# A change to a kernel

A Trainium2 kernel in raw Bass. Each change is traced through the code before it is run; then its result is given, and at the end why.

## The inputs

The reference program's inputs, by name, type and shape:

~~~text
x: float32 [8, 512, 512]
condB_theta: float32 [8]
condB_phi: float32 [8]
itok_B_34_63: int32 [8]
fside_Bx16xSxS_0: float32 [8, 16, 512, 512]
itok_B_0_15: int32 [8]
condB_dt: float32 [8]
mask_Bx1xSxS_bk0: bool [8, 1, 512, 512]
L1_cond_W_ada: float32 [512, 1024]
L1_cond_b_ada: float32 [1024]
L1_cond_Wq: float32 [512, 512]
L1_cond_bq: float32 [512]
L1_cond_Wk: float32 [512, 512]
L1_cond_bk: float32 [512]
L1_cond_Wv: float32 [512, 512]
L1_cond_bv: float32 [512]
L1_cond_Wo: float32 [512, 512]
L1_cond_bo: float32 [512]
L1_cond_W1: float32 [512, 2048]
L1_cond_b1: float32 [2048]
L1_cond_W2: float32 [2048, 512]
L1_cond_b2: float32 [512]
L1_cond_g2: float32 [512]
L1_cond_beta2: float32 [512]
L2_cond_down_W: float32 [128, 512]
L2_cond_down_b: float32 [128]
L2_cond_up_W: float32 [512, 128]
L2_cond_up_b: float32 [512]
L2_cond_expert_W: float32 [16, 128, 128]
L2_cond_expert_b: float32 [16, 128]
L2_cond_domain_emb: float32 [16, 128]
L2_cond_ln_gamma: float32 [512]
L2_cond_ln_beta: float32 [512]
L3_cond_A_grid: float32 [2, 512, 512]
L3_cond_B_grid: float32 [3, 512, 512]
~~~

## The kernel

This version passes the check below. Parts that the changes do not touch are left out, as marked.

~~~python
import math
from contextlib import ExitStack
import concourse.bass as bass
import concourse.mybir as mybir
# ... lines 5 to 10 stand in the diff
S = 512
D = 512
T = S // P
DT = D // P
HEADS = 16
DH = D // HEADS
GH = P // DH
GROUPS = HEADS // GH
STEPS = GROUPS * T
UNITS = STEPS * GH
FF = 2048
FT = FF // P
ADP = 128
EXPERTS = 16
MASKED = -1.0e30
EPS = 1e-5
HALF = D // 2
COND = 2 * D + 4
START = 1
# ... lines 30 to 34 left out
def apart(engine, passed):
    engine.sem_inc(passed, 1)
def identity(nc, pool, ident, zeroed):
    nc.gpsimd.memset(ident[:, :], 0.0).then_inc(zeroed, 1)
# ... lines 39 to 41 left out
def setup(nc, a, cond_dram, bias_dram):
    B = a["x"].shape[0]
    with ExitStack() as ctx:
        def sb(name, shape, dt=F32):
            return ctx.enter_context(nc.sbuf_tensor("su_" + name, shape, dt))
        def sem(name):
            return ctx.enter_context(nc.semaphore("su_" + name))
        ident = sb("ident", [P, P])
        w_ada = sb("w_ada", [P, DT, 2 * D])
        wo = sb("wo", [P, DT, D])
        bv = sb("bv", [P, DT])
        bo = sb("bo", [P, D])
# ... lines 54 to 62 left out
        cond = sb("cond", [B, COND])
        bias = sb("bias", [P, D])
# ... lines 65 to 67 left out
        small_in, wada_in, wo_in = sem("small_in"), sem("wada_in"), sem("wo_in")
        zeroed, ident_made, chain, waved = sem("zeroed"), sem("ident_made"), sem("chain"), sem("waved")
        turned, turned_out, cond_mm, bias_mm = sem("turned"), sem("turned_out"), sem("cond_mm"), sem("bias_mm")
        rows_done, stored = sem("rows_done"), sem("stored")
        SMALL = 7
        with nc.Block() as block:
            @block.sync
            def _(sp):
                sp.dma_start(step_i[:, :], a["itok_B_34_63"].rearrange("(b o) -> b o", o=1)).then_inc(small_in, 16)
                sp.dma_start(freqs[:, :], a["freqs"].partition_broadcast(B)).then_inc(small_in, 16)
# ... lines 78 to 80 left out
                sp.dma_start(b_ada[:, :], a["L1_cond_b_ada"].partition_broadcast(B)).then_inc(small_in, 16)
                sp.dma_start(w_ada[:, :, :], a["L1_cond_W_ada"].rearrange("(t p) n -> p t n", p=P)).then_inc(wada_in, 16)
                sp.dma_start(wo[:, :, :], a["L1_cond_Wo"].rearrange("(t p) n -> p t n", p=P)).then_inc(wo_in, 16)
                sp.dma_start(bv[:, :], a["L1_cond_bv"].rearrange("(t p) -> p t", p=P), allow_slow_non_contiguous=True).then_inc(wo_in, 16)
                sp.dma_start(bo[:, :], a["L1_cond_bo"].partition_broadcast(P)).then_inc(wo_in, 16)
                sp.wait_ge(rows_done, 2)
                sp.dma_start(cond_dram, cond[:, :]).then_inc(stored, 16)
                sp.dma_start(bias_dram, bias[:, :]).then_inc(stored, 16)
                sp.wait_ge(stored, 32)
            @block.gpsimd
            def _(pool):
                identity(nc, pool, ident, zeroed).then_inc(ident_made, 1)
            @block.vector
            def _(dve):
# ... lines 95 to 114 left out
                v.tensor_copy(silu_t[:, :, :].rearrange("p t b -> p (t b)"), ps_t[:, 0:DT * B]).then_inc(turned_out, 1)
                dve.wait_ge(cond_mm, 1)
                v.tensor_tensor(cond[:, 0:2 * D].rearrange("b (c n) -> b c n", c=2), ps_c[0:B, :, :],
                                b_ada[:, :].rearrange("b (c n) -> b c n", c=2), ALU.add).then_inc(chain, 1)
                dve.wait_ge(chain, done[0] + 1)
                v.tensor_scalar(cond[:, 0:D], cond[:, 0:D], 1.0, None, ALU.add).then_inc(chain, 1)
# ... lines 121 to 123 left out
                v.tensor_tensor(bias[:, :], ps_b[:, :], bo[:, :], ALU.add).then_inc(rows_done, 1)
                done_chain = done[0]
            @block.scalar
            def _(act):
# ... lines 128 to 133 left out
            def _(pe):
                pe.wait_ge(ident_made, 1)
                pe.wait_ge(waved, 2)
                for t in range(DT):
                    last = nc.tensor.transpose(ps_t[:, t * B:(t + 1) * B], silu[:, t * P:(t + 1) * P], ident[0:B, 0:B])
# ... lines 139 to 141 left out
                for c in range(2):
                    for t in range(DT):
                        last = nc.tensor.matmul(ps_c[0:B, c, :], silu_t[:, t, :], w_ada[:, t, c * D:(c + 1) * D],
                                                start=(t == 0), stop=(t == DT - 1))
                last.then_inc(cond_mm, 1)
                pe.wait_ge(wo_in, 48)
                for t in range(DT):
                    last = nc.tensor.matmul(ps_b[:, :], bv[:, t:t + 1].to_broadcast([P, P]), wo[:, t, :],
                                            start=(t == 0), stop=(t == DT - 1))
                last.then_inc(bias_mm, 1)
def attention(nc, a, cond_dram, bias_dram, x1_dram):
    B = a["x"].shape[0]
    with ExitStack() as ctx:
        def sb(name, shape, dt=F32):
            return ctx.enter_context(nc.sbuf_tensor("at_" + name, shape, dt))
        def sem(name):
            return ctx.enter_context(nc.semaphore("at_" + name))
# ... lines 159 to 165 stand in the diff
        x_in = sb("x_in", [P, T, D])
        cond = sb("cond", [P, COND])
        rot_a, rot_b = sb("rot_a", [P, D]), sb("rot_b", [P, D])
# ... lines 169 to 185 stand in the diff
        spoilt = [sb(f"spoilt{i}", [P, GH]) for i in range(2)]
        recip = [sb(f"recip{i}", [P, GH]) for i in range(2)]
        recip_b = [sb(f"recip_b{i}", [P, P]) for i in range(2)]
        ctx_t = sb("ctx_t", [P, GROUPS, S])
        ps_s = [bank(f"ps_s{i}") for i in range(2)]
        ps_p = [bank(f"ps_p{i}") for i in range(2)]
        ps_x = [bank(f"ps_x{i}") for i in range(2)]
        ps_m = [bank(f"ps_m{i}") for i in range(2)]
        weights_in, zeroed, ident_made, consts = sem("weights_in"), sem("zeroed"), sem("ident_made"), sem("consts")
        x_landed, cond_landed, mask_landed = sem("x_landed"), sem("cond_landed"), sem("mask_landed")
        bias_landed = [sem(f"bias_landed{i}") for i in range(RING)]
# ... lines 197 to 202 stand in the diff
        probs_turned = sem("probs_turned")
        turned_taken = [sem(f"turned_taken{i}") for i in range(2)]
        recip_made, recip_ready, recip_spread, recip_copied = sem("recip_made"), sem("recip_ready"), sem("recip_spread"), sem("recip_copied")
        spoil_chain = sem("spoil_chain")
# ... lines 207 to 292 stand in the diff
                    ins.then_inc(norm_chain, 1)
                    k[0] += 1
                def ready():
                    dve.wait_ge(norm_chain, START + NORM * n + k[0])
                x4 = x_in[:, :, :].rearrange("p t (f c) -> p (t f) c", c=4)
                y4 = xn[:, :, :].rearrange("p t (f c) -> p (t f) c", c=4)
                sin, cos = cond[:, 2 * D:2 * D + 2], cond[:, 2 * D + 2:2 * D + 4]
                for c in range(2):
                    first, second = x4[:, :, 2 * c], x4[:, :, 2 * c + 1]
                    ready()
                    if c == 0:
                        dve.wait_ge(x_landed, 16 * n + 16)
                        dve.wait_ge(cond_landed, 16 * n + 16)
                    link(v.tensor_scalar(rot_a[:, :], second, sin[:, c:c + 1], None, ALU.mult))
                    yield
                    link(v.tensor_scalar(rot_b[:, :], first, sin[:, c:c + 1], None, ALU.mult))
                    yield
                    ready()
                    link(v.scalar_tensor_tensor(y4[:, :, 2 * c], first, cos[:, c:c + 1], rot_a[:, :], ALU.mult, ALU.add))
                    yield
                    link(v.scalar_tensor_tensor(y4[:, :, 2 * c + 1], second, cos[:, c:c + 1], rot_b[:, :], ALU.mult, ALU.subtract))
                    yield
                ready()
                for t in range(T):
                    link(v.bn_stats(stats[:, t, :], xn[:, t, :]))
                    yield
                ready()
# ... lines 320 to 329 stand in the diff
                    link(v.tensor_scalar(xn[:, t, :], xn[:, t, :], moments[:, t, 0:1], rstd[:, t:t + 1],
                                         ALU.subtract, ALU.mult))
                    yield
# ... lines 333 to 364 stand in the diff
                                  ps_p[u % 2][:, :]).then_inc(turned_taken[u % 2], 1)
                def reciprocal(b, s):
                    dve.wait_ge(probs_ready, UNITS * b + GH * (s + 1))
                    i = s % 2
                    n = 3 * (STEPS * b + s)
                    v.tensor_scalar(spoilt[i][:, :], neg_max[i][:, :], 1.0e10, None, ALU.mult).then_inc(recip_made, 1)
                    v.reciprocal(recip[i][:, :], sums[i][:, :]).then_inc(recip_made, 1)
                    dve.wait_ge(recip_made, n + 2)
                    v.scalar_tensor_tensor(spoilt[i][:, :], neg_max[i][:, :], 1.0e10, spoilt[i][:, :],
                                           ALU.mult, ALU.subtract).then_inc(recip_made, 1)
                    dve.wait_ge(recip_made, n + 3)
                    v.tensor_tensor(recip[i][:, :], recip[i][:, :], spoilt[i][:, :], ALU.add).then_inc(recip_ready, 1)
                def take_ctx(b, s):
                    g, t = s // T, s % T
                    dve.wait_ge(recip_copied, STEPS * b + s + 1)
                    v.tensor_tensor(ctx_t[:, g, t * P:(t + 1) * P], ps_x[s % 2][:, 0:P], recip_b[s % 2][:, :],
                                    ALU.mult).then_inc(ctx_taken, 1)
                def make_mask(n):
                    dve.wait_ge(mask_landed, 16 * n + 16)
# ... lines 384 to 396 stand in the diff
                            take_turned(b, t - 3)
# ... lines 398 to 434 stand in the diff
                                   ps_p[u % 2][:, :]).then_inc(turned_taken[u % 2], 1)
                def copy_recip(b, s):
# ... lines 437 to 457 stand in the diff
                        act.wait_ge(job_taken[i], START + NJ * b + NJ)
                    act.dma_start(x1_dram[b].rearrange("(p t) d -> p t d", t=T), residual[:, :, :]).then_inc(x1_stored, 16)
            @block.tensor
            def _(pe):
                def job(b, n, products):
                    i = n % 2
                    pe.wait_ge(job_taken[i], START + NJ * b + n // 2)
# ... lines 465 to 484 stand in the diff
                    pe.wait_ge(probs_ready, UNITS * b + u + 1)
# ... lines 486 to 492 stand in the diff
                    for i in range(2):
                        pe.wait_ge(turned_taken[i], START + (UNITS // 2) * b + 2 * s + 2)
                    pe.wait_ge(ctx_taken, STEPS * b + s + 1)
                    for t in range(T):
                        for h in range(GH):
                            col = g * P + h * DH
                            last = nc.tensor.matmul(ps_x[s % 2][h * DH:(h + 1) * DH, 0:P], v_sb[:, t, col:col + DH],
                                                    probs_t[s % 2][:, h, t, :], start=(t == 0), stop=(t == T - 1))
                    last.then_inc(ctx_ready, 1)
                    pe.wait_ge(recip_ready, STEPS * b + s + 1)
                    for h in range(GH):
                        last = nc.tensor.matmul(ps_x[s % 2][h * DH:(h + 1) * DH, P:2 * P],
                                                recip[s % 2][:, h:h + 1].to_broadcast([P, DH]), ident[:, :],
# ... lines 506 to 513 stand in the diff
                    for t in range(DT):
                        i = t % 2
                        pe.wait_ge(job_taken[i], START + NJ * b + t // 2)
                        for j in range(T):
                            last = nc.tensor.transpose(ps_m[i][:, j * P:(j + 1) * P], xn[:, j, t * P:(t + 1) * P], ident[:, :])
# ... lines 519 to 540 stand in the diff
        def sb(name, shape, dt=F32):
            return ctx.enter_context(nc.sbuf_tensor("ff_" + name, shape, dt))
        def sem(name):
            return ctx.enter_context(nc.semaphore("ff_" + name))
        def bank(name):
            return ctx.enter_context(nc.psum_tensor("ff_" + name, [P, 512], F32))
        ident = sb("ident", [P, P])
        w1, w2 = sb("w1", [P, DT, FF]), sb("w2", [P, FT, D])
        b1 = sb("b1", [P, FT])
        b2, g2, beta2 = sb("b2", [P, D]), sb("g2", [P, DT]), sb("beta2", [P, DT])
        down, down_t, down_b = sb("down", [P, D]), sb("down_t", [P, DT, ADP]), sb("down_b", [P, 1])
        up, up_t, up_b = sb("up", [P, DT, ADP]), sb("up_t", [P, D]), sb("up_b", [P, D])
        experts, experts_t = sb("experts", [P, EXPERTS, ADP]), sb("experts_t", [P, EXPERTS, ADP])
        gamma, beta = sb("gamma", [P, D]), sb("beta", [P, D])
# ... lines 555 to 563 left out
        power, eps = sb("power", [P, T]), sb("eps", [P, T])
# ... lines 565 to 575 left out
        weights_in, zeroed, ident_made = sem("weights_in"), sem("zeroed"), sem("ident_made")
        pick_chain, picked, consts = sem("pick_chain"), sem("picked"), sem("consts")
        setup_mm, setup_taken = sem("setup_mm"), sem("setup_taken")
        x1_landed, norm_chain, rstd_made, hidden_ready = sem("x1_landed"), sem("norm_chain"), sem("rstd_made"), sem("hidden_ready")
        filled = [sem(f"filled{i}") for i in range(4)]
        taken = [sem(f"taken{i}") for i in range(4)]
        x1_base, expert_chain = sem("x1_base"), sem("expert_chain")
        x2_base, y_chain, rstd_y_made, y_ready, y_stored = sem("x2_base"), sem("y_chain"), sem("rstd_y_made"), sem("y_ready"), sem("y_stored")
        passed = sem("passed")
        eps_chain, gamma_done = sem("eps_chain"), sem("gamma_done")
        JOB_H, JOB_1, JOB_2, JOB_X = 0, DT, DT + FT, DT + FT + T
        JOB_DOWN = JOB_X + DT
        JOB_MIX, JOB_UP = JOB_DOWN + 1, JOB_DOWN + 2
        JOBS = JOB_UP + T
        JOBS += -JOBS % 4
        NJ = JOBS // 4
        EMPTY = range(JOB_UP + T, JOBS)
        NORM = 3 * T
        Y_NORM = 3 * T
        WEIGHTS = 16
        with nc.Block() as block:
            @block.sync
            def _(sp):
                for counted in [*taken, y_stored, x2_base]:
                    sp.sem_inc(counted, START)
                def load(out, array, **how):
                    sp.dma_start(out, array, **how).then_inc(weights_in, 16)
# ... lines 603 to 617 left out
                sp.dma_start(gamma[:, :], a["L2_cond_ln_gamma"].partition_broadcast(P)).then_inc(consts, 16)
                sp.dma_start(beta[:, :], a["L2_cond_ln_beta"].partition_broadcast(P)).then_inc(consts, 16)
# ... lines 620 to 627 left out
                sp.wait_ge(y_stored, START + 16 * B)
                sp.wait_ge(x1_landed, 16 * B + 16)
            @block.gpsimd
            def _(pool):
                g_ = nc.gpsimd
                identity(nc, pool, ident, zeroed).then_inc(ident_made, 1)
                g_.memset(eps[:, :], EPS).then_inc(ident_made, 1)
                pool.wait_ge(ident_made, 2)
                g_.memset(power[:, :], -0.5).then_inc(eps_chain, 1)
                def inverse_deviation(n, out, source, ready, chain_before, made):
                    pool.wait_ge(ready, chain_before)
                    pool.wait_ge(eps_chain, n)
                    g_.tensor_tensor(out[:, :], source[:, :, 1], eps[:, :], ALU.add).then_inc(eps_chain, 1)
                    pool.wait_ge(eps_chain, n + 1)
                    g_.tensor_tensor(out[:, :], out[:, :], power[:, :], ALU.pow).then_inc(made, 1)
                def base_of_x2(b):
                    pool.wait_ge(norm_chain, NORM * b + NORM)
                    pool.wait_ge(x2_base, START + b)
                    pool.wait_ge(taken[(JOB_UP + T - 1) % 4], START + NJ * b)
                    g_.tensor_tensor(x2[:, :, :], x1[:, :, :], b2[:, :].unsqueeze(1).to_broadcast([P, T, D]),
                                     ALU.add).then_inc(x1_base, 1)
                pool.wait_ge(weights_in, 16 * WEIGHTS)
                inverse_deviation(1, rstd, moments, norm_chain, 2 * T, rstd_made)
                with pool.Fori(0, B) as b:
                    base_of_x2(b)
                    inverse_deviation(2 * b + 2, rstd, moments, norm_chain, NORM * b + NORM + 2 * T, rstd_made)
                    pool.wait_ge(filled[(JOB_X + DT - 1) % 4], NJ * b + (JOB_X + DT - 1) // 4 + 1)
                    g_.tensor_tensor(x2[:, :, :], x2[:, :, :], up_b[:, :].unsqueeze(1).to_broadcast([P, T, D]),
                                     ALU.add).then_inc(x2_base, 1)
                    inverse_deviation(2 * b + 3, rstd_y, moments_y, y_chain, Y_NORM * b + 2 * T, rstd_y_made)
                    pool.wait_ge(y_chain, Y_NORM * b + Y_NORM)
                    pool.wait_ge(consts, 32)
                    g_.tensor_tensor(y[:, :, :], y[:, :, :], gamma[:, :].unsqueeze(1).to_broadcast([P, T, D]),
                                     ALU.mult).then_inc(gamma_done, 1)
                    pool.wait_ge(gamma_done, b + 1)
                    g_.tensor_tensor(y[:, :, :], y[:, :, :], beta[:, :].unsqueeze(1).to_broadcast([P, T, D]),
                                     ALU.add).then_inc(y_ready, 1)
# ... lines 665 to 671 left out
            def normalise(dve, v, out, source, moments, rstd, chain):
                for t in range(T):
                    v.tensor_scalar(out[:, t, :], source[:, t, :], moments[:, t, 0:1], rstd[:, t:t + 1],
                                    ALU.subtract, ALU.mult).then_inc(chain, 1)
            @block.vector
            def _(dve):
# ... lines 678 to 683 left out
                dve.wait_ge(weights_in, 16 * WEIGHTS)
                dve.wait_ge(ident_made, 1)
# ... lines 686 to 705 left out
                dve.wait_ge(rstd_made, 1)
                normalise(dve, v, hidden, x1, moments, rstd, norm_chain)
                with dve.Fori(0, B) as b:
                    def take(job):
                        dve.wait_ge(filled[job % 4], NJ * b + job // 4 + 1)
                        return ps[job % 4][:, :]
                    for t in range(1, DT, 2):
                        v.tensor_scalar(ht[:, t, :], take(JOB_H + t), g2[:, t:t + 1], beta2[:, t:t + 1],
                                        ALU.mult, ALU.add).then_inc(taken[(JOB_H + t) % 4], 1)
# ... lines 715 to 718 left out
                    v.tensor_scalar(expert[0][:, :], ident[:, :], pick_now[:, EXPERTS:EXPERTS + 1], None,
                                    ALU.mult).then_inc(expert_chain, 1)
                    for e in range(EXPERTS):
                        dve.wait_ge(expert_chain, E + 3 + e)
                        v.scalar_tensor_tensor(expert[(e + 1) % 2][:, :], experts_t[:, e, :], pick_now[:, e:e + 1],
                                               expert[e % 2][:, :], ALU.mult, ALU.add).then_inc(expert_chain, 1)
# ... lines 725 to 749 left out
            def _(act):
                act.wait_ge(weights_in, 16 * WEIGHTS)
                with act.Fori(0, B) as b:
# ... lines 753 to 755 left out
                    for t in range(0, DT, 2):
                        nc.scalar.activation(ht[:, t, :], take(JOB_H + t), ACT.Identity, scale=g2[:, t:t + 1],
                                             bias=beta2[:, t:t + 1]).then_inc(taken[(JOB_H + t) % 4], 1)
                    for t in range(FT):
                        nc.scalar.activation(act_t[:, t, :], take(JOB_1 + t), ACT.Gelu_apprx_sigmoid,
                                             bias=b1[:, t:t + 1]).then_inc(taken[(JOB_1 + t) % 4], 1)
                    for t in range(0, DT, 2):
                        nc.scalar.copy(x2t[:, t, :], take(JOB_X + t)).then_inc(taken[(JOB_X + t) % 4], 1)
                    nc.scalar.activation(low[:, :], take(JOB_DOWN), ACT.Gelu,
                                         bias=down_b[:, 0:1]).then_inc(taken[JOB_DOWN % 4], 1)
            @block.tensor
            def _(pe):
# ... lines 768 to 821 left out
def stencil(nc, a, y_dram, edge_dram, ghost_dram, out_dram):
    B = a["x"].shape[0]
    W = D + 2
    with ExitStack() as ctx:
        def sb(name, shape, dt=F32):
            return ctx.enter_context(nc.sbuf_tensor("st_" + name, shape, dt))
        def sem(name):
            return ctx.enter_context(nc.semaphore("st_" + name))
        raw = [sb(f"raw{i}", [P, T, D]) for i in range(4)]
# ... lines 831 to 840 left out
        cols = sb("cols", [P, T, 2, W])
# ... lines 842 to 853 left out
        passed = sem("passed")
        LINKS = 24
        with nc.Block() as block:
            @block.sync
            def _(sp):
# ... lines 859 to 892 left out
            def _(pool):
                g_ = nc.gpsimd
# ... lines 895 to 907 left out
            def _(dve):
# ... lines 909 to 994 left out
def program(nc, a, out_dram):
    B = a["x"].shape[0]
    def scratch(name, shape):
        return nc.dram_tensor(name, shape, F32, kind="Internal").ap()
    cond_dram, bias_dram = scratch("cond_rows", [B, COND]), scratch("bias_rows", [P, D])
# ... lines 1000 to 1018 left out
~~~

## The check

Each version is built for the chip and then run in the instruction-level simulator with its race detector on. The run must end, and the outputs must be finite and agree with the reference within bounds. A version can fail by a data race, a semaphore race, a deadlock, NaN or inf, wrong values, a read of memory that it has not written, or a refusal by the build. The simulator fills memory that was never written with NaN and refuses most reads of bytes that still belong to an earlier tile.

## Change 1, to the kernel above

~~~diff
--- before.py
+++ after.py
@@ -5,6 +5,8 @@
 from concourse.alu_op_type import AluOpType as ALU
 ACT = mybir.ActivationFunctionType
 F32 = mybir.dt.float32
+F32R = mybir.dt.float32r
+BF16 = mybir.dt.bfloat16
 I32 = mybir.dt.int32
 U8 = mybir.dt.uint8
 P = 128
@@ -159,7 +161,9 @@
         def bank(name):
             return ctx.enter_context(nc.psum_tensor("at_" + name, [P, 512], F32))
         ident = sb("ident", [P, P])
-        wq, wk, wv, wo = (sb(n, [P, DT, D]) for n in ("wq", "wk", "wv", "wo"))
+        split = [[sb(f"{n}_{part}", [P, DT, D], F32R) for part in ("hi", "lo")] for n in ("wq", "wk", "wv")]
+        wq, wk, wv = split
+        wo = sb("wo", [P, DT, D])
         bq_raw, bq, bk = sb("bq_raw", [P, GROUPS]), sb("bq", [P, GROUPS]), sb("bk", [P, GROUPS])
         bo = sb("bo", [P, D])
         power, eps = sb("power", [P, T]), sb("eps", [P, T])
@@ -169,17 +173,19 @@
         stats = sb("stats", [P, T, 6])
         moments = sb("moments", [P, T, 2])
         rstd = sb("rstd", [P, T])
-        xn = sb("xn", [P, T, D])
+        xn = x_in
         residual = sb("residual", [P, T, D])
         mask_in = sb("mask_in", [P, T, S], U8)
-        masked_add = sb("masked_add", [P, T, S])
-        xt = sb("xt", [P, DT, S])
+        masked_add = sb("masked_add", [P, T, S], BF16)
+        xt = [sb(f"xt_{part}", [P, DT, S], F32R) for part in ("hi", "lo")]
         v_sb = sb("v_sb", [P, T, D])
-        qt = [sb(f"qt{i}", [P, S]) for i in range(2)]
-        kt = [sb(f"kt{i}", [P, S]) for i in range(2)]
-        RING = 4
+        q_parts = [sb(f"q_{part}", [P, S], F32R) for part in ("hi", "lo")]
+        k_parts = [sb(f"k_{part}", [P, S], F32R) for part in ("hi", "lo")]
+        q_stack = [sb(f"q_stack{i}", [P, GH, S], F32R) for i in range(2)]
+        k_stack = [sb(f"k_stack{i}", [P, GH, S], F32R) for i in range(2)]
+        RING = 8
         passed = ctx.enter_context(nc.semaphore("at_passed"))
-        probs = [sb(f"probs{i}", [P, GH, S]) for i in range(RING)]
+        probs = [sb(f"probs{i}", [P, S]) for i in range(RING)]
         probs_t = [sb(f"probs_t{i}", [P, GH, T, P]) for i in range(2)]
         neg_max = [sb(f"neg_max{i}", [P, GH]) for i in range(2)]
         sums = [sb(f"sums{i}", [P, GH]) for i in range(2)]
@@ -197,6 +203,8 @@
         mask_made, bias_masked = sem("mask_made"), sem("bias_masked")
         norm_chain, rstd_made, xn_ready, residual_made = sem("norm_chain"), sem("rstd_made"), sem("xn_ready"), sem("residual_made")
         mod_chain = sem("mod_chain")
+        rounded, weights_split = sem("rounded"), sem("weights_split")
+        stacked = [sem(f"stacked{i}") for i in range(2)]
         job_filled = [sem(f"job_filled{i}") for i in range(2)]
         job_taken = [sem(f"job_taken{i}") for i in range(2)]
         scores_ready, scores_biased, probs_ready = sem("scores_ready"), sem("scores_biased"), sem("probs_ready")
@@ -207,86 +215,106 @@
         ctx_ready, ctx_taken, x1_made, x1_stored = sem("ctx_ready"), sem("ctx_taken"), sem("x1_made"), sem("x1_stored")
         JOBS = 4 + T + 2 * GROUPS + T
         NJ = JOBS // 2
-        JOB_X, JOB_V, JOB_QK, JOB_O = 0, DT, DT + T, DT + T + 2 * GROUPS
+        JOB_X, JOB_QK, JOB_V, JOB_O = 0, DT, DT + 2, DT + T + 2 * GROUPS
+        PARTS = DT + 2 * GROUPS
+        STACKS = 16 * 4 * GH
+        MOD = 2 * T
         NORM = 8 + 3 * T
-        bias_dram_tiles = a["fside_Bx16xSxS_0"].rearrange("b (g h) (p t) k -> b g t p h k", h=GH, t=T)
-        def q_slot(g):
-            return (g - 1) * T * GH + 7
+        bias_dram_tiles = a["fside_Bx16xSxS_0"].rearrange("b h (p t) k -> b h t p k", t=T)
+        def job_q(g):
+            return JOB_QK if g == 0 else JOB_V + T + 2 * (g - 1)
+        def slot_q(g):
+            return (g - 1) * T * GH + 4
+        def slot_o(j):
+            return (STEPS - T + j + 3) * GH
         with nc.Block() as block:
             @block.sync
             def _(sp):
-                for counted in [*job_taken, *turned_taken, x1_stored, mod_chain, norm_chain]:
+                for counted in [*job_taken, *turned_taken, *stacked, x1_stored, mod_chain, norm_chain]:
                     sp.sem_inc(counted, START)
-                for w, n in ((wq, "Wq"), (wk, "Wk"), (wv, "Wv"), (wo, "Wo")):
+                def next_inputs(n):
+                    sp.dma_start(x_in[:, :, :], a["x"][n].rearrange("(p t) d -> p t d", t=T)).then_inc(x_landed, 16)
+                    sp.dma_start(cond[:, :], cond_dram[n].partition_broadcast(P)).then_inc(cond_landed, 16)
+                    sp.dma_start(mask_in[:, :, :], a["mask_Bx1xSxS_bk0"][n, 0].rearrange("(p t) k -> p t k", t=T)).then_inc(mask_landed, 16)
+                def stack(b, g, which):
+                    job = job_q(g) + which
+                    parts, out = ((q_parts, q_stack), (k_parts, k_stack))[which]
+                    sp.wait_ge(job_taken[job % 2], START + NJ * b + job // 2 + 1)
+                    apart(sp, passed)
+                    for h in range(GH):
+                        for row, part in enumerate(((0, 1, 0, 1), (0, 0, 1, 1))[which]):
+                            sp.dma_start(out[g % 2][row * DH:(row + 1) * DH, h, :].bitcast(F32),
+                                         parts[part][h * DH:(h + 1) * DH, :].bitcast(F32)).then_inc(stacked[which], 16)
+                next_inputs(0)
+                for w, n in ((residual, "Wq"), (ctx_t, "Wk"), (v_sb, "Wv"), (wo, "Wo")):
                     sp.dma_start(w[:, :, :], a["L1_cond_" + n].rearrange("(t p) n -> p t n", p=P)).then_inc(weights_in, 16)
                 sp.dma_start(bq_raw[:, :], a["L1_cond_bq"].rearrange("(t p) -> p t", p=P), allow_slow_non_contiguous=True).then_inc(weights_in, 16)
                 sp.dma_start(bk[:, :], a["L1_cond_bk"].rearrange("(t p) -> p t", p=P), allow_slow_non_contiguous=True).then_inc(weights_in, 16)
                 sp.dma_start(bo[:, :], bias_dram).then_inc(weights_in, 16)
-                def next_inputs(n):
-                    sp.dma_start(x_in[:, :, :], a["x"][n].rearrange("(p t) d -> p t d", t=T)).then_inc(x_landed, 16)
-                    sp.dma_start(cond[:, :], cond_dram[n].partition_broadcast(P)).then_inc(cond_landed, 16)
-                    sp.dma_start(mask_in[:, :, :], a["mask_Bx1xSxS_bk0"][n, 0].rearrange("(p t) k -> p t k", t=T)).then_inc(mask_landed, 16)
-                next_inputs(0)
                 with sp.Fori(0, B) as b:
                     following = sp.snap((b + 1) % B)
-                    for s in range(STEPS):
-                        if s == 4:
-                            sp.wait_ge(norm_chain, START + NORM * b + NORM)
+                    for u in range(UNITS):
+                        s, h = u // GH, u % GH
+                        for g in range(GROUPS):
+                            if u == (slot_q(g) + 8 if g else RING - 1):
+                                stack(b, g, 0)
+                            if u == (slot_q(g) + 12 if g else RING - 1):
+                                stack(b, g, 1)
+                        if u == 16:
+                            sp.wait_ge(residual_made, T * b + T)
                             apart(sp, passed)
-                            sp.wait_ge(xn_ready, b + 1)
                             sp.wait_ge(mask_made, b + 1)
                             apart(sp, passed)
                             next_inputs(following)
-                        sp.wait_ge(probs_turned, UNITS * b + GH * (s + 1))
+                        sp.wait_ge(probs_turned, UNITS * b + u + 1)
                         apart(sp, passed)
-                        sp.dma_start(probs[s % RING][:, :, :], bias_dram_tiles[b, s // T, s % T]).then_inc(bias_landed[s % RING], 16)
+                        sp.dma_start(probs[u % RING][:, :], bias_dram_tiles[b, (s // T) * GH + h, s % T]).then_inc(bias_landed[u % RING], 16)
                 sp.wait_ge(x1_stored, START + 16 * B)
             @block.gpsimd
             def _(pool):
                 g_ = nc.gpsimd
                 identity(nc, pool, ident, zeroed).then_inc(ident_made, 1)
-                g_.memset(power[:, :], -0.5).then_inc(consts, 1)
-                g_.memset(eps[:, :], EPS).then_inc(consts, 1)
+                g_.memset(power[:, :], -0.5).then_inc(ident_made, 1)
+                g_.memset(eps[:, :], EPS).then_inc(ident_made, 1)
                 def inverse_deviation(n):
                     pool.wait_ge(norm_chain, START + NORM * n + 8 + 2 * T)
-                    pool.wait_ge(mod_chain, START + 4 * n)
+                    pool.wait_ge(mod_chain, START + MOD * n)
                     g_.tensor_tensor(rstd[:, :], moments[:, :, 1], eps[:, :], ALU.add).then_inc(mod_chain, 1)
-                    pool.wait_ge(mod_chain, START + 4 * n + 1)
+                    pool.wait_ge(mod_chain, START + MOD * n + 1)
                     g_.tensor_tensor(rstd[:, :], rstd[:, :], power[:, :], ALU.pow).then_inc(rstd_made, 1)
-                def modulate(n):
-                    pool.wait_ge(norm_chain, START + NORM * n + NORM)
-                    pool.wait_ge(rstd_made, n + 1)
-                    scale = cond[:, 0:D].unsqueeze(1).to_broadcast([P, T, D])
-                    shift = cond[:, D:2 * D].unsqueeze(1).to_broadcast([P, T, D])
-                    g_.tensor_tensor(xn[:, :, :], xn[:, :, :], scale, ALU.mult).then_inc(mod_chain, 1)
-                    pool.wait_ge(mod_chain, START + 4 * n + 2)
-                    g_.tensor_tensor(xn[:, :, :], xn[:, :, :], shift, ALU.add).then_inc(xn_ready, 1)
-                    pool.wait_ge(xn_ready, n + 1)
-                    g_.nop().then_inc(mod_chain, 2)
-                def mask_step(b, s):
-                    if s == 0:
+                def modulate(n, t):
+                    if t == 0:
+                        pool.wait_ge(norm_chain, START + NORM * n + NORM)
+                        pool.wait_ge(rstd_made, n + 1)
+                    g_.tensor_tensor(xn[:, t, :], xn[:, t, :], cond[:, 0:D], ALU.mult).then_inc(mod_chain, 1)
+                    pool.wait_ge(mod_chain, START + MOD * n + 2 + 2 * t)
+                    g_.tensor_tensor(xn[:, t, :], xn[:, t, :], cond[:, D:2 * D],
+                                     ALU.add).then_inc(xn_ready if t == T - 1 else mod_chain, 1)
+                def mask_unit(b, u):
+                    if u == 0:
                         pool.wait_ge(mask_made, b + 1)
-                    pool.wait_ge(bias_landed[s % RING], 16 * (STEPS // RING) * b + 16 * (s // RING + 1))
-                    g_.tensor_tensor(probs[s % RING][:, :, :], probs[s % RING][:, :, :],
-                                     masked_add[:, s % T, :].unsqueeze(1).to_broadcast([P, GH, S]),
+                    pool.wait_ge(bias_landed[u % RING], 16 * (UNITS // RING) * b + 16 * (u // RING + 1))
+                    g_.tensor_tensor(probs[u % RING][:, :], probs[u % RING][:, :], masked_add[:, (u // GH) % T, :],
                                      ALU.add).then_inc(bias_masked, 1)
-                def residual_of(b):
-                    pool.wait_ge(x1_stored, START + 16 * b)
-                    g_.tensor_tensor(residual[:, :, :], xn[:, :, :], bo[:, :].unsqueeze(1).to_broadcast([P, T, D]),
-                                     ALU.add).then_inc(residual_made, 1)
-                pool.wait_ge(consts, 3)
+                def residual_of(b, t):
+                    if t == 0:
+                        pool.wait_ge(x1_stored, START + 16 * b)
+                    g_.tensor_tensor(residual[:, t, :], xn[:, t, :], bo[:, :], ALU.add).then_inc(residual_made, 1)
+                pool.wait_ge(ident_made, 3)
                 inverse_deviation(0)
-                modulate(0)
+                for t in range(T):
+                    modulate(0, t)
                 pool.wait_ge(weights_in, 16 * 7)
+                pool.wait_ge(weights_split, 6)
                 with pool.Fori(0, B) as b:
-                    for s in range(STEPS):
-                        mask_step(b, s)
-                        if s == 1:
-                            residual_of(b)
-                        if s == 11:
+                    for u in range(UNITS):
+                        mask_unit(b, u)
+                        if 6 <= u < 6 + T:
+                            residual_of(b, u - 6)
+                        if u == 42:
                             inverse_deviation(b + 1)
-                        if s == 13:
-                            modulate(b + 1)
+                        if u >= 53 and (u - 53) % 3 == 0 and (u - 53) // 3 < T:
+                            modulate(b + 1, (u - 53) // 3)
             def norm_steps(dve, v, n):
                 k = [0]
                 def link(ins):
@@ -320,10 +348,8 @@
                 apart(dve, passed)
                 for t in range(T):
                     link(v.bn_aggr(moments[:, t, :], stats[:, t, :]))
-                yield
-                yield
-                yield
-                yield
+                for _ in range(8):
+                    yield
                 dve.wait_ge(rstd_made, n + 1)
                 ready()
                 for t in range(T):
@@ -333,32 +359,49 @@
             @block.vector
             def _(dve):
                 v = nc.vector
-                dve.wait_ge(weights_in, 16 * 7)
-                v.tensor_scalar(bq[:, :], bq_raw[:, :], DH ** -0.5, None, ALU.mult).then_inc(consts, 1)
                 dve.sem_inc(ctx_taken, 2)
                 for _ in norm_steps(dve, v, 0):
                     pass
-                def take_job(b, job, out, scale=None, bias=None, add=None):
+                dve.wait_ge(weights_in, 16 * 7)
+                v.tensor_scalar(bq[:, :], bq_raw[:, :], DH ** -0.5, None, ALU.mult).then_inc(consts, 1)
+                v.tensor_scalar(residual[:, :, :], residual[:, :, :], DH ** -0.5, None, ALU.mult).then_inc(consts, 1)
+                dve.wait_ge(consts, 2)
+                for k, (raw, (hi, lo)) in enumerate(zip((residual, ctx_t, v_sb), split)):
+                    v.tensor_copy(hi[:, :, :], raw[:, :, :]).then_inc(weights_split, 1)
+                    dve.wait_ge(weights_split, 2 * k + 1)
+                    v.tensor_tensor(lo[:, :, :], raw[:, :, :], hi[:, :, :].bitcast(F32), ALU.subtract).then_inc(weights_split, 1)
+                dve.wait_ge(weights_split, 6)
+                def take_job(b, job, out, add=None):
                     i = job % 2
                     dve.wait_ge(job_filled[i], NJ * b + job // 2 + 1)
                     if add is not None:
-                        return v.tensor_tensor(out, ps_m[i][:, :], add, ALU.add)
-                    if bias is not None:
-                        return v.tensor_scalar(out, ps_m[i][:, :], bias, None, ALU.add).then_inc(job_taken[i], 1)
-                    return v.tensor_copy(out, ps_m[i][:, :]).then_inc(job_taken[i], 1)
+                        v.tensor_tensor(out, ps_m[i][:, :], add, ALU.add).then_inc(job_taken[i], 1)
+                    else:
+                        v.tensor_copy(out, ps_m[i][:, :]).then_inc(job_taken[i], 1)
+                def take_rest(b, job, part, hi, lo, bias=None):
+                    dve.wait_ge(rounded, PARTS * b + part + 1)
+                    i = job % 2
+                    if bias is None:
+                        v.tensor_tensor(lo, ps_m[i][:, :], hi.bitcast(F32), ALU.subtract).then_inc(job_taken[i], 1)
+                    else:
+                        v.scalar_tensor_tensor(lo, ps_m[i][:, :], bias, hi.bitcast(F32), ALU.add,
+                                               ALU.subtract).then_inc(job_taken[i], 1)
+                def rest_q(b, g):
+                    take_rest(b, job_q(g), DT + 2 * g, q_parts[0][:, :], q_parts[1][:, :], bq[:, g:g + 1])
+                def rest_k(b, g):
+                    take_rest(b, job_q(g) + 1, DT + 2 * g + 1, k_parts[0][:, :], k_parts[1][:, :], bk[:, g:g + 1])
                 def bias_and_max(b, u):
                     s, h = u // GH, u % GH
                     dve.wait_ge(scores_ready, UNITS * b + u + 1)
-                    if h == 0:
-                        dve.wait_ge(bias_masked, STEPS * b + s + 1)
+                    dve.wait_ge(bias_masked, UNITS * b + u + 1)
                     apart(dve, passed)
-                    tile = probs[s % RING][:, h, :].rearrange("p (k t) -> p t k", t=T)
+                    tile = probs[u % RING][:, :].rearrange("p (k t) -> p t k", t=T)
                     v.tensor_tensor_reduce(tile, ps_s[u % 2][:, :].rearrange("p (t k) -> p t k", t=T), tile,
                                            -1.0, 3.0e38, ALU.add, ALU.min,
                                            neg_max[s % 2][:, h:h + 1]).then_inc(scores_biased, 1)
                 def take_turned(b, u):
                     s, h = u // GH, u % GH
-                    dve.wait_ge(probs_turned, UNITS * b + u + 1 + RING * GH)
+                    dve.wait_ge(probs_turned, UNITS * b + u + 1 + RING)
                     if h == 1:
                         dve.wait_ge(ctx_ready, STEPS * b + s + 1)
                     v.tensor_copy(probs_t[s % 2][:, h, :, :].rearrange("p t k -> p (t k)"),
@@ -384,13 +427,14 @@
                     v.tensor_scalar(masked_add[:, :, :], mask_in[:, :, :], MASKED, None, ALU.mult).then_inc(mask_made, 1)
                 make_mask(0)
                 with dve.Fori(0, B) as b:
-                    for t in (1, 3):
-                        take_job(b, JOB_X + t, xt[:, t, :])
+                    for t in range(DT):
+                        take_rest(b, JOB_X + t, t, xt[0][:, t, :], xt[1][:, t, :])
+                    rest_q(b, 0)
+                    rest_k(b, 0)
                     for t in (1, 3):
                         take_job(b, JOB_V + t, v_sb[:, t, :])
-                    take_job(b, JOB_QK + 1, kt[0][:, :], bias=bk[:, 0:1])
                     norm = None
-                    for t in range(UNITS + 8):
+                    for t in range(UNITS + 9):
                         if t < UNITS:
                             bias_and_max(b, t)
                         if t - 3 >= 0 and t - 3 < UNITS and (t - 3) % 2:
@@ -398,37 +442,48 @@
                         if t - 2 >= 0 and t - 2 < UNITS and (t - 2) % GH == GH - 1:
                             reciprocal(b, (t - 2) // GH)
                         for g in range(1, GROUPS):
-                            if t == q_slot(g) + 1:
-                                take_job(b, JOB_QK + 2 * g + 1, kt[g % 2][:, :], bias=bk[:, g:g + 1])
+                            if t == slot_q(g) + 1:
+                                rest_q(b, g)
+                            if t == slot_q(g) + 1 + GH:
+                                rest_k(b, g)
                         if t >= 8 and (t - 8) % GH == GH - 1:
                             take_ctx(b, (t - 8) // GH)
                         if t == 24:
-                            dve.wait_ge(residual_made, b + 1)
                             norm = norm_steps(dve, v, b + 1)
                         if norm:
                             next(norm, None)
                         if t == UNITS - 2:
-                            dve.wait_ge(bias_masked, STEPS * b + STEPS)
+                            dve.wait_ge(bias_masked, UNITS * b + UNITS)
                             make_mask(b + 1)
-                    dve.wait_ge(residual_made, b + 1)
-                    for t in range(T):
-                        i = (JOB_O + t) % 2
-                        take_job(b, JOB_O + t, residual[:, t, :], add=residual[:, t, :]).then_inc(job_taken[i], 1)
+                        for j in range(T):
+                            if t == slot_o(j):
+                                dve.wait_ge(residual_made, T * b + T)
+                                take_job(b, JOB_O + j, residual[:, j, :], add=residual[:, j, :])
             @block.scalar
             def _(act):
-                def take_job(b, job, out, scale=1.0, bias=0.0):
+                def take_job(b, job, out):
                     i = job % 2
                     act.wait_ge(job_filled[i], NJ * b + job // 2 + 1)
-                    nc.scalar.activation(out, ps_m[i][:, :], ACT.Identity, scale=scale, bias=bias).then_inc(job_taken[i], 1)
+                    nc.scalar.copy(out, ps_m[i][:, :]).then_inc(job_taken[i], 1)
+                def round_job(b, job, out, bias=0.0):
+                    i = job % 2
+                    act.wait_ge(job_filled[i], NJ * b + job // 2 + 1)
+                    nc.scalar.activation(out, ps_m[i][:, :], ACT.Identity, bias=bias).then_inc(rounded, 1)
+                def round_q(b, g):
+                    act.wait_ge(stacked[0], START + STACKS * (GROUPS * b + g))
+                    round_job(b, job_q(g), q_parts[0][:, :], bq[:, g:g + 1])
+                def round_k(b, g):
+                    act.wait_ge(stacked[1], START + STACKS * (GROUPS * b + g))
+                    round_job(b, job_q(g) + 1, k_parts[0][:, :], bk[:, g:g + 1])
                 def exponent(b, u):
                     s, h = u // GH, u % GH
                     act.wait_ge(scores_biased, UNITS * b + u + 1)
-                    tile = probs[s % RING][:, h, :]
+                    tile = probs[u % RING][:, :]
                     nc.scalar.activation(tile, tile, ACT.Exp, scale=-1.0, bias=neg_max[s % 2][:, h:h + 1],
                                          accum_out=sums[s % 2][:, h:h + 1]).then_inc(probs_ready, 1)
                 def take_turned(b, u):
                     s, h = u // GH, u % GH
-                    act.wait_ge(probs_turned, UNITS * b + u + 1 + RING * GH)
+                    act.wait_ge(probs_turned, UNITS * b + u + 1 + RING)
                     if h == 0:
                         act.wait_ge(ctx_ready, STEPS * b + s + 1)
                     nc.scalar.copy(probs_t[s % 2][:, h, :, :].rearrange("p t k -> p (t k)"),
@@ -437,21 +492,24 @@
                     act.wait_ge(recip_spread, STEPS * b + s + 1)
                     act.wait_ge(ctx_taken, STEPS * b + s + 1)
                     nc.scalar.copy(recip_b[s % 2][:, :], ps_x[s % 2][:, P:2 * P]).then_inc(recip_copied, 1)
-                act.wait_ge(consts, 3)
+                act.wait_ge(consts, 1)
                 with act.Fori(0, B) as b:
-                    for t in (0, 2):
-                        take_job(b, JOB_X + t, xt[:, t, :])
+                    for t in range(DT):
+                        round_job(b, JOB_X + t, xt[0][:, t, :])
+                    round_q(b, 0)
+                    round_k(b, 0)
                     for t in (0, 2):
                         take_job(b, JOB_V + t, v_sb[:, t, :])
-                    take_job(b, JOB_QK, qt[0][:, :], scale=DH ** -0.5, bias=bq[:, 0:1])
                     for t in range(UNITS + 8):
                         if t < UNITS:
                             exponent(b, t)
                         if t - 3 >= 0 and t - 3 < UNITS and (t - 3) % 2 == 0:
                             take_turned(b, t - 3)
                         for g in range(1, GROUPS):
-                            if t == q_slot(g) + 1:
-                                take_job(b, JOB_QK + 2 * g, qt[g % 2][:, :], scale=DH ** -0.5, bias=bq[:, g:g + 1])
+                            if t == slot_q(g) + 1:
+                                round_q(b, g)
+                            if t == slot_q(g) + 1 + GH:
+                                round_k(b, g)
                         if t >= 8 and (t - 8) % GH == GH - 1:
                             copy_recip(b, (t - 8) // GH)
                     for i in range(2):
@@ -465,20 +523,21 @@
                     for k, (lhs, rhs) in enumerate(products):
                         last = nc.tensor.matmul(ps_m[i][:, :], lhs, rhs, start=(k == 0), stop=(k == len(products) - 1))
                     last.then_inc(job_filled[i], 1)
-                def project_qk(b, g):
+                def parts(left, l_at, right, r_at):
+                    return [(left[i][l_at], right[j][r_at]) for i, j in ((0, 0), (0, 1), (1, 0))]
+                def project(b, w, n, g):
                     cols = slice(g * P, (g + 1) * P)
-                    job(b, JOB_QK + 2 * g, [(wq[:, t, cols], xt[:, t, :]) for t in range(DT)])
-                    job(b, JOB_QK + 2 * g + 1, [(wk[:, t, cols], xt[:, t, :]) for t in range(DT)])
+                    job(b, n, [pair for t in range(DT)
+                               for pair in parts(w, (slice(None), t, cols), xt, (slice(None), t, slice(None)))])
                 def scores(b, u):
                     s, h = u // GH, u % GH
                     g, t = s // T, s % T
                     if s % T == 0 and h == 0:
                         for i in range(2):
-                            pe.wait_ge(job_taken[i], START + NJ * b + (JOB_QK + 2 * g) // 2 + 1)
+                            pe.wait_ge(stacked[i], START + STACKS * (GROUPS * b + g + 1))
                     if u >= 2:
                         pe.wait_ge(scores_biased, UNITS * b + u - 1)
-                    rows = slice(h * DH, (h + 1) * DH)
-                    nc.tensor.matmul(ps_s[u % 2][:, :], qt[g % 2][rows, t * P:(t + 1) * P], kt[g % 2][rows, :],
+                    nc.tensor.matmul(ps_s[u % 2][:, :], q_stack[g % 2][:, h, t * P:(t + 1) * P], k_stack[g % 2][:, h, :],
                                      start=True, stop=True).then_inc(scores_ready, 1)
                 def turn(b, u):
                     s, h = u // GH, u % GH
@@ -486,7 +545,7 @@
                     pe.wait_ge(turned_taken[u % 2], START + (UNITS // 2) * b + u // 2)
                     for t in range(T):
                         last = nc.tensor.transpose(ps_p[u % 2][:, t * P:(t + 1) * P],
-                                                   probs[s % RING][:, h, t:S:T], ident[:, :])
+                                                   probs[u % RING][:, t:S:T], ident[:, :])
                     last.then_inc(probs_turned, 1)
                 def context(b, s):
                     g = s // T
@@ -506,8 +565,9 @@
                                                 start=True, stop=True)
                     last.then_inc(recip_spread, 1)
                 pe.wait_ge(weights_in, 16 * 7)
-                pe.wait_ge(ident_made, 1)
-                pe.sem_inc(probs_turned, RING * GH)
+                pe.wait_ge(weights_split, 6)
+                pe.wait_ge(ident_made, 3)
+                pe.sem_inc(probs_turned, RING)
                 pe.sem_inc(ctx_ready, 2)
                 with pe.Fori(0, B) as b:
                     pe.wait_ge(xn_ready, b + 1)
@@ -519,22 +579,28 @@
                         last.then_inc(job_filled[i], 1)
                     for i in range(2):
                         pe.wait_ge(job_taken[i], START + NJ * b + 2)
+                    project(b, wq, job_q(0), 0)
+                    project(b, wk, job_q(0) + 1, 0)
                     for j in range(T):
-                        job(b, JOB_V + j, [(xt[:, t, j * P:(j + 1) * P], wv[:, t, :]) for t in range(DT)])
-                    project_qk(b, 0)
-                    for t in range(UNITS + 4):
+                        job(b, JOB_V + j, [pair for t in range(DT)
+                                           for pair in parts(xt, (slice(None), t, slice(j * P, (j + 1) * P)),
+                                                             wv, (slice(None), t, slice(None)))])
+                    for t in range(slot_o(T - 1) + 1):
                         for g in range(1, GROUPS):
-                            if t == q_slot(g):
-                                project_qk(b, g)
+                            if t == slot_q(g):
+                                project(b, wq, job_q(g), g)
+                            if t == slot_q(g) + GH:
+                                project(b, wk, job_q(g) + 1, g)
                         if t < UNITS:
                             scores(b, t)
                         if 0 <= t - 2 < UNITS:
                             turn(b, t - 2)
-                        if t >= 4 and (t - 4) % GH == GH - 1:
+                        if t >= 4 and (t - 4) % GH == GH - 1 and (t - 4) // GH < STEPS:
                             context(b, (t - 4) // GH)
-                    pe.wait_ge(ctx_taken, STEPS * b + STEPS + 2)
-                    for j in range(T):
-                        job(b, JOB_O + j, [(ctx_t[:, g, j * P:(j + 1) * P], wo[:, g, :]) for g in range(GROUPS)])
+                        for j in range(T):
+                            if t == slot_o(j):
+                                pe.wait_ge(ctx_taken, STEPS * b + STEPS - T + j + 1 + 2)
+                                job(b, JOB_O + j, [(ctx_t[:, g, j * P:(j + 1) * P], wo[:, g, :]) for g in range(GROUPS)])
 def feed_forward(nc, a, x1_dram, y_dram):
     B = a["x"].shape[0]
     with ExitStack() as ctx:
~~~

### Trace

1. The diff, hunk by hunk.
   - F32R and BF16 are named.
   - Wq, Wk and Wv become hi/lo F32R pairs.
   - `xn = x_in`; masked_add goes to BF16; xt becomes a pair.
   - q_parts, k_parts, q_stack and k_stack are new. RING goes to 8, with one `[P, S]` probs tile per unit.
   - Semaphores rounded, weights_split and stacked[2] are new; job numbers and slots move.
   - SP gains `stack`, per-unit bias loads, and next_inputs at u == 16.
   - Pool does mask, modulate and residual per slice; MOD = 8.
   - norm_steps yields eight times before rstd.
   - DVE splits weights and takes rests. ACT rounds.
   - PE multiplies parts and does JOB_O inside the loop.

2. Space, bytes per partition: six split weights 49152, wo 8192, xt 16384, stacks 32768, parts 8192, probs 16384, probs_t 16384. x_in, residual, v_sb and ctx_t add 32768; cond and rot 8208; masked_add and mask_in 6144; bo 2048; ident and recip_b 1536; small tiles about 350. The sum is about 198500. The Trainium skill's SBUF page gives about 208 KiB (212992) usable on trn2. It fits by over 14000.

3. Does in-place rotation damage its inputs? For c = 0, rot_a takes lane 1 and rot_b lane 0. After `ready()`, lane 0 is written from lane 0 and rot_a, then lane 1 from lane 1 and rot_b. Lanes 2 and 3 belong to c = 1. No lane is read after its overwrite.

4. Who still reads x_in when the next x lands? Residual adds run at u = 6..9, and SP waits `residual_made, T * b + T`. PE transposes precede iteration b's turns; before u = 16 SP has met probs_turned 64b+16, with 8 from the initial increment, so eight turns of b are done. DVE starts the next norm behind `x_landed`. The removed DVE wait on residual_made is replaced through this chain.

5. The removed `pool.wait_ge(xn_ready, n + 1)`: can residual_of(b, 3) read slice 3 before its shift add lands? Slices 0..2 are covered by mod_chain waits of the following modulate. Slice 3 signals only xn_ready. residual_of(b, 3) runs at u = 9, after mask_unit(b, 8), which waits for slot 0's second bias load; SP issued that load after probs_turned 64b+9, one turn of iteration b, and PE began b with `pe.wait_ge(xn_ready, b + 1)`. An indirect chain does order it.

6. mod_chain: 1 (eps add) + 4 multiplies + 3 adds = 8 = MOD. At t = 0 the wait is START+2; at t = 3 it is START+8, and the count is 1+6+1 = 8. Next inverse_deviation waits START+8. They agree.

7. Start-up. residual, ctx_t and v_sb hold raw Wq, Wk and Wv after weights_in (7 loads: four weights, bq, bk, bo). DVE scales residual, waits consts 2, then copies hi, waits 2k+1, and subtracts. Pool and PE wait `weights_split, 6` before residual, v_sb or ctx_t is reused. ACT waits consts 1, the bq write, which itself follows weights_in and so covers bk. ident_made reaches 3: identity, power, eps.

8. Jobs. JOBS = 20, NJ = 10. X is 0..3, QK of group 0 is 4 and 5, V is 6..9, later groups 10..15, O 16..19. For X, ACT rounds into hi and increments rounded; DVE waits `PARTS * b + part + 1` and subtracts from the same ps_m bank, then increments job_taken. So the two PSUM readers never overlap. Bank 0 at job 16 waits START+10b+8; earlier even jobs are 0, 2, ..., 14, eight of them.

9. Stacks. Four row blocks by four heads make 16 DMAs, 256 = STACKS. Does ACT overwrite q_parts while they are copied? round_q waits `START + STACKS * (GROUPS * b + g)`, all earlier groups. DVE's lo follows rounded. Does a stack overwrite q_stack[g % 2] still used by g-2? SP waits for the group's job; PE issued that job at slot 4, 20 or 36, after the last score of g-2, and the skill's TensorE page states matmuls complete in order. Group 0 of the next iteration follows the same way. Scores read only after both stacked counts are full.

10. Is the stacked product right? q rows are hi, lo, hi, lo; k rows hi, hi, lo, lo. Their sum is all four cross terms over 128 rows. Projections drop only lo·lo. Wq and bq both carry DH^-0.5, so the removed ACT scale is accounted for.

11. Could SP block the ring? Group 0 stacks at u = 7, needing only jobs 4 and 5, which need no SP work of this iteration beyond x already loaded. Group 1: q at u = 12, needing DVE t = 5; k at u = 16, needing DVE t = 9, with bias 0..15 already issued. PE at t = 16 has turned through 13, while SP reaching u = 16 needs turn 7. Group 3: k at u = 48, same offsets. No cycle.

12. Norm timing. DVE starts at t = 24; aggregates at t = 36; waits rstd at t = 44. Pool's inverse_deviation is at u = 42, which needs bias 42, hence turn 34, met by about PE t = 36. Modulates at u = 53, 56, 59, 62 follow DVE t = 47. make_mask at t = 62 waits all 64 masks; bias 63 needs turn 55.

13. Tail. slot_o = 60, 64, 68, 72. take_ctx(s) is at t = 4s+11: s = 12 at 59, s = 15 at 71. PE at 60 waits 16b+15 = 2+16b+13. DVE's range ends at t = 72, taking O3; ACT's ends at 71 with copy_recip(15); context is bounded by STEPS. ctx_t columns j need s = 12+j, exactly what is awaited.

14. Ring. bias_landed per slot counts 8 loads per iteration; `16 * 8 * b + 16 * (u // 8 + 1)` agrees. A reload of slot u % 8 follows turn u-8. masked_add in BF16 rounds -1e30 slightly; exp of it stays 0. It is written in SBUF, not PSUM.

15. Operand types. Matmul pairs are F32R on both sides; hi and lo are written as F32R by DVE or ACT. Stack DMAs are F32 to F32 through bitcast, so no cast falls on an SP queue, which the skill's DMA page would forbid. Whether the build wants F32R operands produced directly by a rounding instruction, the Trainium skill does not say.

16. Weighing: no unordered access, count mismatch or cycle emerged. The riskiest new access is the Pool read of xn slice 3 in residual_of, closed by `pe.wait_ge(xn_ready, b + 1)` through the turn and bias-load chain. The remaining doubt is a build check on the bitcast F32R stacks. A pass is expected.

Verdict before the run: it passes the check (chance of passing: 77 in 100).

### Result

The version passed the check.

## Why change 1 passed

A near version failed with a data race:

~~~text
RaceCondition: Single-core race (core 0)
READ(at_eps) without proper synchronization with prior op WRITE(at_eps) which is Pool instruction #11, but this READ is only synchronized with Pool instructions through #8.
Prior Instruction I-950 :  PL Memset out=[dt.float32@at_eps_set:[[4, 128], [1, 4]]] mode=Const constant=925353388  update:S[at_ident_made]++1
Current Instruction I-953 :  PL TensorTensor wait:S[at_mod_chain]>=1 out=[dt.float32@at_rstd_set:[[4, 128], [1, 4]]] in=[dt.float32@at_moments_set+1:[[8, 128], [2, 4]], dt.float32@at_eps_set:[[4, 128], [1, 4]]] op=AluOpType.add  update:S[at_mod_chain]++1
Prior Instruction Traceback:
  File
~~~

From that version to this one:

~~~diff
--- before.py
+++ after.py
@@ -301,4 +301,5 @@
                         pool.wait_ge(x1_stored, START + 16 * b)
                     g_.tensor_tensor(residual[:, t, :], xn[:, t, :], bo[:, :], ALU.add).then_inc(residual_made, 1)
+                pool.wait_ge(ident_made, 3)
                 inverse_deviation(0)
                 for t in range(T):
~~~

The easiest place to break is the Pool start-up. The change moves the signals of both constant memsets from `consts` to `ident_made`: `g_.memset(power[:, :], -0.5).then_inc(ident_made, 1)` and `g_.memset(eps[:, :], EPS).then_inc(ident_made, 1)`. The old kernel ordered them before their readers with `pool.wait_ge(consts, 3)`. Now `pool.wait_ge(ident_made, 3)` does so: identity, power and eps give one increment each, so 3 means that all three have completed.

The near version differs only by that line. Its message names the pair: I-950, the Memset of at_eps, which updates at_ident_made, and I-953, the TensorTensor that reads at_eps. I-953 waits on at_mod_chain>=1, which SP's START increment supplies, and the code before it waits on `norm_chain`, which DVE raises. Neither follows the memset; the read was synchronized through Pool #8 only, the write being #11. The same wait also covers `power`, which the later pow reads; a race there is not named by the message.

The deciding rule: a Pool read of what an earlier Pool instruction wrote needs a semaphore path from that write, or an explicit drain between them. The skill's GPSIMD page requires such a wait where another core wrote the partitions. Here both operands cover the same 128 partitions, so harm to the near version on a chip is not shown (not run).

The trace in hindsight. The forecast was right. Step 7 came nearest to the deciding line: "ident_made reaches 3: identity, power, eps". It did not set `pool.wait_ge(ident_made, 3)` against the Pool's own read of eps, so the risk that the near run exposes was counted but not closed. Step 16 put the greatest risk in the read of xn slice 3, whose chain in step 5 recounts correctly. The pass settles step 15's doubt about the build and the bitcast F32R operands, for the builder and simulator only. Step 7 takes its first increment through `identity`, some of whose lines are left out.

To carry over. When a change moves the signals of constant memsets to another semaphore, check that the same engine's first reader of each constant waits for a count that includes those memsets; waits on chains raised by other engines did not order the Pool read of `eps`.
